# A change to a kernel

A Trainium2 kernel in raw Bass. Each change is traced through the code before it is run; then its result is given, and at the end why.

## The inputs

From the reference program:

~~~python
kernel_name = 'mk_seq_postln_d2_jaxref_r8_98fd07'
~~~

The reference program's inputs, by name, type and shape:

~~~text
L0_attn_hidden_states: float32 [1, 1024, 512]
L0_attn_w_q_down: float32 [512, 192]
L0_attn_w_q_up_nope: float32 [192, 4096]
L0_attn_w_q_up_rope: float32 [192, 2048]
L0_attn_w_kv_down: float32 [512, 64]
L0_attn_w_k_rope: float32 [512, 64]
L0_attn_w_uk: float32 [4096, 64]
L0_attn_w_uv: float32 [4096, 64]
L0_attn_w_out: float32 [4096, 512]
L0_ffn_W: float32 [512, 512]
L0_ffn_b: float32 [512]
L0_ffn_A: float32 [64, 512]
L0_ffn_B: float32 [512, 64]
L0_ffn_gate_w: float32 [4, 512]
L0_ffn_gate_b: float32 [4]
L1_attn_w_qkv: float32 [1536, 512]
L1_attn_q_ln_w: float32 [512]
L1_attn_q_ln_b: float32 [512]
L1_attn_k_ln_w: float32 [512]
L1_attn_k_ln_b: float32 [512]
L1_attn_w_out: float32 [512, 512]
L1_ffn_ln_w: float32 [512]
L1_ffn_gate_w: float32 [1792, 512]
L1_ffn_up_w: float32 [1792, 512]
L1_ffn_down_w: float32 [512, 1792]
~~~

## The kernel

This version passes the check below. Parts that the changes do not touch are left out, as marked.

~~~python
from contextlib import ExitStack
import numpy as np
import concourse.bass as bass
from concourse import mybir
F32 = mybir.dt.float32
F32R = mybir.dt.float32r
BF16 = mybir.dt.bfloat16
ACT = mybir.ActivationFunctionType
ALU = mybir.AluOpType
AX = mybir.AxisListType
P = 128
S = 1024
D = 512
ST = S // P
DK = D // P
# ... lines 16 to 20 left out
def rope_tables():
# ... lines 22 to 25 left out
    f = np.arange(S, dtype=np.float32)[None, :] * inv[:, None]
# ... lines 27 to 31 left out
    def sb(self, name, shape, dt=F32):
        return self.ctx.enter_context(self.nc.sbuf_tensor(name, shape, dt))
# ... lines 34 to 40 left out
def three(pe, out, terms, start=True, stop=True):
    for n, (l, r) in enumerate(terms):
        last = pe.matmul(out, l, r, start=start and n == 0, stop=stop and n == len(terms) - 1)
    return last
def stage_latent(nc, io, keep):
    with ExitStack() as ctx:
        al = Alloc(nc, ctx)
        xT_h = al.sb("xT_h", [P, DK, S], F32R)
        xT_l = al.sb("xT_l", [P, DK, S], F32R)
# ... lines 50 to 53 left out
        k_f = al.sb("k_f", [P, S])
        k_sw = al.sb("k_sw", [P, S])
        tr = [al.ps(f"tr{i}", [P, DK, P]) for i in range(2)]
        pj = [al.ps(f"pj{i}", [P, BANK]) for i in range(4)]
        pc = al.ps("pc", [P, ST, KVL])
        x_in, wd_in = [al.sem(f"a_x_in{n}") for n in range(2)], al.sem("a_wd_in")
# ... lines 60 to 65 left out
        with nc.Block() as block:
            @block.sync
            def _(sp):
                x = io["x"].rearrange("b (j p) d -> p (b j) d", p=P)
                for n in range(2):
                    sp.dma_start(keep.x[:, 4 * n:4 * n + 4, :], x[:, 4 * n:4 * n + 4, :]).then_inc(x_in[n], 16)
# ... lines 72 to 97 left out
            def _(pe):
                pe.wait_ge(const_ok, 8)
                for j in range(ST):
                    pe.wait_ge(x_in[j // 4], 16)
                    if j >= 2:
                        pe.wait_ge(xTl_ok, j - 1)
                    for k in range(DK):
                        last = pe.transpose(tr[j % 2][:, k, :], keep.x[:, j, k * P:(k + 1) * P], keep.ident[:])
                    last.then_inc(xT_ps, 1)
                pe.wait_ge(wdl_ok, 1)
                for n in range(2):
                    pe.wait_ge(xTl_ok, 4 * n + 4)
                    half = slice(n * BANK, (n + 1) * BANK)
                    for t, (c, m) in enumerate(tiles):
# ... lines 112 to 119 left out
                kv = slice(QL, QL + KVL)
                for j in range(ST):
                    cols = slice(j * P, (j + 1) * P)
# ... lines 123 to 129 left out
            def _(act):
                for j in range(ST):
                    act.wait_ge(xT_ps, j + 1)
                    act.copy(xT_h[:, :, j * P:(j + 1) * P], tr[j % 2][:]).then_inc(xTh_ok, 1)
                for n in range(2):
                    half = slice(n * BANK, (n + 1) * BANK)
                    act.wait_ge(proj_ps, 4 * n + 1)
                    act.copy(keep.cqa_h[:, half], pj[0][:]).then_inc(act_ev, 1)
                    act.wait_ge(proj_ps, 4 * n + 2)
                    act.copy(keep.cqb_hh[64:128, half], pj[1][0:64, :]).then_inc(done, 1)
                    act.copy(keep.cqb_hh[0:64, half], pj[1][0:64, :]).then_inc(act_ev, 1)
                    act.wait_ge(proj_ps, 4 * n + 3)
                    act.copy(k_f[0:64, half], pj[2][0:64, :]).then_inc(act_ev, 1)
                    act.wait_ge(act_ev, 4 * n + 3)
                    act.wait_ge(kf_ok, n + 1)
                    act.copy(keep.k_h[:, half], k_f[:, half]).then_inc(act_ev, 1)
                act.wait_ge(ckv_ps, 1)
                act.copy(keep.ckv[:], pc[:]).then_inc(done, 1)
            @block.vector
            def _(dve):
# ... lines 150 to 152 left out
                dve.tensor_tensor(wd_l[:], wd_f[:], wd_h[:].bitcast(F32), ALU.subtract).then_inc(wdl_ok, 1)
                for j in range(ST):
                    dve.wait_ge(xTh_ok, j + 1)
                    dve.tensor_tensor(xT_l[:, :, j * P:(j + 1) * P], tr[j % 2][:],
                                      xT_h[:, :, j * P:(j + 1) * P].bitcast(F32), ALU.subtract).then_inc(xTl_ok, 1)
                rope = slice(64, 128)
                for n in range(2):
                    half = slice(n * BANK, (n + 1) * BANK)
                    dve.wait_ge(act_ev, 4 * n + 1)
                    dve.tensor_tensor(keep.cqa_l[:, half], pj[0][:], keep.cqa_h[:, half].bitcast(F32),
                                      ALU.subtract).then_inc(dve_ev, 1)
                    dve.wait_ge(act_ev, 4 * n + 2)
                    dve.tensor_tensor(keep.cqb_l[0:64, half], pj[1][0:64, :], keep.cqb_hh[0:64, half].bitcast(F32),
                                      ALU.subtract).then_inc(dve_ev, 1)
# ... lines 167 to 173 left out
                    dve.tensor_tensor(keep.k_l[:, half], k_f[:, half], keep.k_h[:, half].bitcast(F32),
                                      ALU.subtract).then_inc(done, 1)
def stage_mla(nc, io, keep):
    with ExitStack() as ctx:
        al = Alloc(nc, ctx)
# ... lines 179 to 185 left out
        q_f = [al.sb(f"q_f{e}", [P, S]) for e in range(2)]
        q_sw = [al.sb(f"q_sw{e}", [P, S]) for e in range(2)]
        q_h = [al.sb(f"q_h{e}", [P, S], F32R) for e in range(2)]
        q_l = [al.sb(f"q_l{e}", [P, S], F32R) for e in range(2)]
        probs = [al.sb(f"probs{i}", [P, S]) for i in range(4)]
        stat = al.sb("stat", [P, 3, 4])
        pt = [al.sb(f"pt{g}", [P, 2, 4 * (g + 1), BANK]) for g in range(2)]
        ol_h, ol_l = al.sb("ol_h", [P, S], F32R), al.sb("ol_l", [P, S], F32R)
        wo_h, wo_l = al.sb("wo_h", [P, D], F32R), al.sb("wo_l", [P, D], F32R)
        sc = [al.ps(f"sc{i}", [P, S]) for i in range(2)]
        tb = [al.ps(f"tb{i}", [P, 4, P]) for i in range(2)]
        mb = [al.ps(f"mb{i}", [P, BANK]) for i in range(2)]
        names = ("wq_in wo_in scores negmax exp recip pnorm pt_ps pt_ev pv olat_h olat_l wt_ps wt_ev wlat_ps wlat_ev "
                 "wsplit qp qlat qdve qadd qh ql wo_ps wo_h wo_l op acc").split()
        (wq_in, wo_in, scores, negmax, exped, recip, pnorm, pt_ps, pt_ev, pv, olat_h, olat_l, wt_ps, wt_ev, wlat_ps,
# ... lines 201 to 209 left out
        def load_q(sp, r):
            cols = lambda w, c0, n, r0, r1: io[w][r0:r1, bass.ds(r * c0, n)]
            sp.dma_start(nope_a[:], cols("w_q_up_nope", 2 * DN, 2 * DN, 0, P)).then_inc(wq_in, 16)
            sp.dma_start(nope_b[:], cols("w_q_up_nope", 2 * DN, 2 * DN, P, QL)).then_inc(wq_in, 16)
            for w, r0, r1 in ((wa_f, 0, P), (wb_f, P, QL)):
                src = cols("w_q_up_rope", 2 * DR, 2 * DR, r0, r1)
                heads = w[:, 0:2 * P].rearrange("p (e c) -> p e c", e=2)
                swapped = w[:, 2 * P:3 * P].rearrange("p (e t f) -> p e t f", e=2, t=2)
                sp.dma_start(heads[:, :, KVL:P], src.rearrange("p (e c) -> p e c", e=2)).then_inc(wq_in, 16)
                halves = src.rearrange("p (e t f) -> p e t f", e=2, t=2)
                for t in range(2):
                    sp.dma_start(swapped[:, :, t, :], halves[:, :, 1 - t, :]).then_inc(wq_in, 16)
        def load_o(sp, r):
            rows = lambda w: io[w][bass.ds(r * 2 * DV, 2 * DV), :].rearrange("(e d) n -> d e n", e=2)
            sp.dma_start(wuv[:], rows("w_uv")).then_inc(wo_in, 16)
            sp.dma_start(wout[:], rows("w_out")).then_inc(wo_in, 16)
# ... lines 226 to 228 left out
        with nc.Block() as block:
# ... lines 230 to 247 left out
            def _(pe):
# ... lines 249 to 264 left out
                def queries(r, first):
                    pe.wait_ge(wsplit, 4 * r + 4)
                    for n in range(6):
                        t, half = n // 2, slice((n % 2) * BANK, (n % 2 + 1) * BANK)
# ... lines 269 to 274 left out
                        cols = slice(t * P, (t + 1) * P)
# ... lines 276 to 279 left out
                def score(p, n):
                    i, e = n // 2, n % 2
                    if n >= 2:
                        pe.wait_ge(exped, NS * p + n - 1)
# ... lines 284 to 286 left out
                    rows = slice(i * P, (i + 1) * P)
                    width = (i + 1) * P
                    for c0 in range(0, width, BANK):
                        w = min(BANK, width - c0)
                        keys = slice(c0, c0 + w)
                        diagonal = c0 + w == width
                        last = three(pe, sc[n % 2][:, keys], [
                            (q_h[e][:, rows], keep.k_h[:, keys]), (q_h[e][:, rows], keep.k_l[:, keys]),
                            (q_l[e][:, rows], keep.k_h[:, keys])], stop=not diagonal)
# ... lines 296 to 298 left out
                    last.then_inc(scores, 1)
                def turn(p, n):
                    pe.wait_ge(pnorm, NS * p + n + 1)
                    for g, (m, j0, nb) in enumerate(groups):
# ... lines 303 to 325 left out
                def out_tile(p, j, more):
# ... lines 327 to 339 left out
                    rows = slice(j * P, (j + 1) * P)
                    three(pe, mb[bank][:], [(ol_h[:, rows], wo_h[:]), (ol_h[:, rows], wo_l[:]),
                                            (ol_l[:, rows], wo_h[:])]).then_inc(op, 1)
# ... lines 343 to 373 left out
            def _(act):
                def weights(r):
                    act.wait_ge(wt_ps, r + 1)
                    act.copy(nope_t[:].rearrange("p e c -> p (e c)"), mb[0][:, 0:2 * QL]).then_inc(wt_ev, 1)
                def weights2(r):
                    act.wait_ge(wlat_ps, r + 1)
                    for w, m, c in ((wa_f, P, 0), (wb_f, 64, P)):
                        act.copy(w[:, 0:2 * P].rearrange("p (e c) -> p e c", e=2)[:, :, 0:KVL],
# ... lines 382 to 387 left out
                def split_queries(r):
                    for e in range(2):
                        act.wait_ge(qadd, 2 * r + e + 1)
                        act.copy(q_h[e][:], q_f[e][:]).then_inc(qh_ok, 1)
                def exp(p, n):
                    act.wait_ge(negmax, NS * p + n + 1)
                    w, s = (n // 2 + 1) * P, n % 4
                    act.activation(probs[s][:, 0:w], sc[n % 2][:, 0:w], ACT.Exp, bias=stat[:, 0, s:s + 1],
                                   accum_out=stat[:, 1, s:s + 1]).then_inc(exped, 1)
                def turned(p, n):
                    i, e = n // 2, n % 2
                    for g, (m, j0, nb) in enumerate(groups):
                        if m == n:
                            act.wait_ge(pt_ps, NG * p + g + 1)
                            act.copy(pt[i // 4][:, e, j0:j0 + nb, (i % 4) * P:(i % 4 + 1) * P],
                                     tb[g % 2][:, 0:nb, :]).then_inc(pt_ev, 1)
                def latent_out(p, g):
                    act.wait_ge(pv, 2 * p + g + 1)
                    from_one(act, op, 8 * p)
                    act.copy(ol_h[:, g * BANK:(g + 1) * BANK], mb[0][:]).then_inc(olat_h, 1)
                def pair(p, more):
# ... lines 409 to 425 left out
                    act.copy(wo_h[:], mb[1][:]).then_inc(woh_ok, 1)
# ... lines 427 to 436 left out
            def _(dve):
                def split_weights(r):
# ... lines 439 to 444 left out
                    dve.tensor_tensor(wa_l[:], wa_f[:], wa_h[:].bitcast(F32), ALU.subtract).then_inc(wsplit, 1)
                    dve.tensor_tensor(wb_hl[64:128, :], wb_f[:], wb_hl[0:64, :].bitcast(F32),
                                      ALU.subtract).then_inc(wsplit, 1)
                def rope_queries(r):
                    rope = slice(64, 128)
                    for n in range(6):
                        half = slice((n % 2) * BANK, (n % 2 + 1) * BANK)
# ... lines 452 to 456 left out
                        else:
                            for e in range(2):
                                rows = slice(64 * e, 64 * e + 64)
                                last = dve.scalar_tensor_tensor(
                                    out=q_sw[e][rope, half], in0=bank[rows, :], scalar=SCALE0,
                                    in1=keep.sin[rows, half], op0=ALU.mult, op1=ALU.mult)
                            last.then_inc(qdve, 1)
                def row_max(p, n):
                    dve.wait_ge(scores, NS * p + n + 1)
                    dve.tensor_reduce(stat[:, 0, n % 4:n % 4 + 1], sc[n % 2][:, 0:(n // 2 + 1) * P], AX.X, ALU.max,
                                      negate=True).then_inc(negmax, 1)
                def normalise(p, n):
                    s, w = n % 4, (n // 2 + 1) * P
                    dve.wait_ge(exped, NS * p + n + 1)
# ... lines 471 to 474 left out
                def latent_out(p, g):
                    dve.wait_ge(olat_h, 2 * p + g + 1)
                    half = slice(g * BANK, (g + 1) * BANK)
                    dve.tensor_tensor(ol_l[:, half], mb[0][:], ol_h[:, half].bitcast(F32), ALU.subtract).then_inc(olat_l, 1)
# ... lines 479 to 482 left out
                def pair(p, more):
# ... lines 484 to 495 left out
                    dve.tensor_tensor(wo_l[:], mb[1][:], wo_h[:].bitcast(F32), ALU.subtract).then_inc(wol_ok, 1)
# ... lines 497 to 508 left out
            def _(pool):
                def queries(r):
# ... lines 511 to 517 left out
                    for e in range(2):
                        pool.wait_ge(qh_ok, 2 * r + e + 1)
                        pool.tensor_tensor(q_l[e][:], q_f[e][:], q_h[e][:].bitcast(F32), ALU.subtract).then_inc(ql_ok, 1)
# ... lines 521 to 523 left out
class Norm:
# ... lines 525 to 544 left out
    def apply(self, dve, t, x):
        dve.tensor_scalar(x, x, self.mv[:, t, 0:1], self.rs[:, t:t + 1], ALU.subtract, ALU.mult).then_inc(self.x_ok, 1)
RANKS = (8, 16, 32, 64)
MR = RANKS[-1]
NR = len(RANKS)
# ... lines 550 to 552 left out
def stage_route(nc, io, keep):
    with ExitStack() as ctx:
        al = Alloc(nc, ctx)
# ... lines 556 to 560 left out
        xT_h, xT_l = al.sb("x1T_h", [P, DK, S], F32R), al.sb("x1T_l", [P, DK, S], F32R)
# ... lines 562 to 564 left out
        tr = [al.ps(f"c_tr{i}", [P, DK, P]) for i in range(2)]
# ... lines 566 to 569 left out
        w_in, b_in, tr_ps, tr_h, tr_l, ag_ps, ag_ev, route, biased, out_ps, out_ev = (
            al.sem("c_" + n) for n in names.split())
        jobs = [([w_f[:, t, k * P:(k + 1) * P] for k in range(DK)], (wT_h, wT_l), slice(t * P, (t + 1) * P)) for t in range(DK)]
        jobs += [([ag_f[:, k * P:(k + 1) * P] for k in range(DK)], (agT_h, agT_l), slice(0, MR + NR))]
        jobs += [([b_f[:, t, :] for t in range(DK)], (bT_h, bT_l), slice(0, P))]
        JX = len(jobs)
        jobs += [([keep.x[:, j, k * P:(k + 1) * P] for k in range(DK)], (xT_h, xT_l), slice(j * P, (j + 1) * P)) for j in range(ST)]
        JL = len(jobs)
        jobs += [([ag[:, 4 * n + t, 0:MR] for t in range(4)], (loT_h[:, 4 * n:4 * n + 4], loT_l[:, 4 * n:4 * n + 4]),
                  slice(0, P)) for n in range(2)]
        def shape(n):
            src, dst, cols = jobs[n]
            return src[0].shape[0], src[0].shape[1]
        with nc.Block() as block:
            @block.sync
            def _(sp):
# ... lines 586 to 592 left out
                for n, name in enumerate(("q_ln_w", "q_ln_b", "k_ln_w", "k_ln_b")):
                    sp.dma_start(keep.qk_ln[:, n, :], io["L1_attn_" + name].partition_broadcast(P)).then_inc(keep.ln_in, 16)
            @block.tensor
            def _(pe):
                def turn(n):
                    rows, cols = shape(n)
                    if n >= 2:
                        pe.wait_ge(tr_l, n - 1)
                    for b, src in enumerate(jobs[n][0]):
                        last = pe.transpose(tr[n % 2][0:cols, b, 0:rows], src, keep.ident[0:rows, 0:rows])
# ... lines 603 to 609 left out
                for n in range(2):
                    pe.wait_ge(tr_l, JX + 4 * n + 4)
                    for t in range(4):
                        cols = slice((4 * n + t) * P, (4 * n + t + 1) * P)
# ... lines 614 to 619 left out
                def ffn(j, start):
                    cols = slice(j * P, (j + 1) * P)
# ... lines 622 to 645 left out
            def _(act):
                def split(n):
                    rows, cols = shape(n)
                    act.wait_ge(tr_ps, n + 1)
                    dst = jobs[n][1][0]
                    act.copy(dst[:, :, jobs[n][2]], tr[n % 2][0:cols, :, 0:rows]).then_inc(tr_h, 1)
                for n in range(JX):
                    split(n)
                n1.root(act)
                for n in range(JX, JL):
                    split(n)
                for n in range(2):
                    act.wait_ge(ag_ps, n + 1)
                    act.copy(ag[:, 4 * n:4 * n + 4, :], pag[n][:]).then_inc(ag_ev, 1)
                for n in range(JL, JL + 2):
                    split(n)
                n2.root(act)
            @block.vector
            def _(dve):
                def split(n):
                    rows, cols = shape(n)
                    dst_h, dst_l = jobs[n][1]
                    dve.wait_ge(tr_h, n + 1)
                    dve.tensor_tensor(dst_l[:, :, jobs[n][2]], tr[n % 2][0:cols, :, 0:rows],
                                      dst_h[:, :, jobs[n][2]].bitcast(F32), ALU.subtract).then_inc(tr_l, 1)
# ... lines 671 to 673 left out
                for n in range(JX):
                    split(n)
                n1.inverse(dve)
                for j in range(ST):
                    n1.apply(dve, j, keep.x[:, j, :])
                    if j >= 1:
                        split(JX + j - 1)
                split(JL - 1)
                scores = ag[:, :, MR:MR + NR]
# ... lines 683 to 688 left out
                dve.tensor_reduce(top[:], scores, AX.X, ALU.max).then_inc(route, 1)
                dve.wait_ge(route, 2)
                dve.tensor_tensor(less[:], scores, top[:].unsqueeze(2).to_broadcast([P, ST, NR]), ALU.is_lt).then_inc(route, 1)
# ... lines 692 to 695 left out
                for r in range(1, NR):
                    c0, c1 = RANKS[r - 1], RANKS[r]
                    dve.tensor_tensor(ag[:, :, c0:c1], ag[:, :, c0:c1],
                                      less[:, :, r - 1:r].to_broadcast([P, ST, c1 - c0]), ALU.mult).then_inc(route, 1)
                for n in range(JL, JL + 2):
                    split(n)
# ... lines 702 to 717 left out
def stage_qkv(nc, io, keep):
    with ExitStack() as ctx:
        al = Alloc(nc, ctx)
        xT_h, xT_l = al.sb("x2T_h", [P, DK, S], F32R), al.sb("x2T_l", [P, DK, S], F32R)
        NW = 3 * D // P
        wT_h, wT_l = al.sb("wqkvT_h", [P, DK, 3 * D], F32R), al.sb("wqkvT_l", [P, DK, 3 * D], F32R)
        tr = [al.ps(f"d_tr{i}", [P, DK, P]) for i in range(2)]
# ... lines 725 to 727 left out
        tr_ps, tr_h, tr_l, out_ps, clip, scaled_q, scaled_k, done = (al.sem("d_" + n) for n in names.split())
        jobs = [([keep.x[:, j, k * P:(k + 1) * P] for k in range(DK)], xT_h, xT_l, slice(j * P, (j + 1) * P)) for j in range(ST)]
        jobs += [([keep.wqkv[:, t, k * P:(k + 1) * P] for k in range(DK)], wT_h, wT_l, slice(t * P, (t + 1) * P)) for t in range(NW)]
        order = [(j, c) for c in range(2) for j in range(ST)] + [(j, 2) for j in range(ST)]
        dest = (keep.q, keep.k, keep.v)
        with nc.Block() as block:
            @block.tensor
            def _(pe):
                pe.wait_ge(keep.wqkv_in, 16)
                for n, (src, h, l, cols) in enumerate(jobs):
                    if n >= 2:
                        pe.wait_ge(tr_l, n - 1)
                    for k in range(DK):
                        last = pe.transpose(tr[n % 2][:, k, :], src[k], keep.ident[:])
                    last.then_inc(tr_ps, 1)
                for n, (j, c) in enumerate(order):
# ... lines 744 to 747 left out
                    rows, cols = slice(j * P, (j + 1) * P), slice(c * D, (c + 1) * D)
                    terms = []
                    for k in range(DK):
                        terms += [(xT_h[:, k, rows], wT_h[:, k, cols]), (xT_l[:, k, rows], wT_h[:, k, cols]),
                                  (xT_h[:, k, rows], wT_l[:, k, cols])]
                    three(pe, po[n % 4][:], terms).then_inc(out_ps, 1)
            @block.scalar
            def _(act):
                for n, (src, h, l, cols) in enumerate(jobs):
                    act.wait_ge(tr_ps, n + 1)
                    act.copy(h[:, :, cols], tr[n % 2][:]).then_inc(tr_h, 1)
                nq.root(act)
            @block.vector
            def _(dve):
                for n, (src, h, l, cols) in enumerate(jobs):
                    dve.wait_ge(tr_h, n + 1)
                    dve.tensor_tensor(l[:, :, cols], tr[n % 2][:], h[:, :, cols].bitcast(F32), ALU.subtract).then_inc(tr_l, 1)
                for n, (j, c) in enumerate(order):
# ... lines 766 to 782 left out
                    dve.scalar_tensor_tensor(out=keep.q[:, j, :], in0=keep.qk_ln[:, 1, :], scalar=SCALE1,
                                             in1=keep.q[:, j, :], op0=ALU.mult, op1=ALU.add).then_inc(done, 1)
            @block.gpsimd
            def _(pool):
                pool.wait_ge(keep.ln_in, 64)
                for j in range(ST):
                    pool.wait_ge(nq.x_ok, j + 1)
                    pool.tensor_tensor(keep.k[:, j, :], keep.k[:, j, :], keep.qk_ln[:, 2, :], ALU.mult).then_inc(scaled_k, 1)
                for j in range(ST):
                    pool.wait_ge(scaled_k, j + 1)
                    pool.tensor_tensor(keep.k[:, j, :], keep.k[:, j, :], keep.qk_ln[:, 3, :], ALU.add).then_inc(done, 1)
H1 = 32
HG = 4
GROUPS = H1 // HG
EX = 16
def alibi_columns():
    m = np.arange(1, H1 + 1, dtype=np.float32) * np.float32(8.0 / H1)
    slope = np.float32(1.0) / np.power(np.float32(2.0), m)
    bits = slope.view(np.uint32)
    slope_h = ((bits + np.uint32(0x800)) & np.uint32(0xFFFFF000)).view(np.float32)
    slope_l = slope - slope_h
    q, k = (np.zeros((GROUPS, P, ST, HG, EX), np.float32) for _ in range(2))
    pos = (np.arange(ST)[None, :] * P + np.arange(P)[:, None]).astype(np.float32)[None, :, :, None]
    sh, sl = (x.reshape(GROUPS, 1, 1, HG) for x in (slope_h, slope_l))
    k[..., 0] = k[..., 1] = 1.0
    q[..., 2], q[..., 3], q[..., 4], q[..., 5] = sh, sl, -pos, -pos
    k[..., 2], k[..., 3], k[..., 4], k[..., 5] = pos, pos, sh, sl
    return q, k
CHUNKS = [(j, half) for half in range(2) for j in range(4 * (half + 1))]
M_STEPS = HG * ST
E_STEPS = HG * len(CHUNKS)
def m_step(n):
    return n % HG, ST - 1 - n // HG
def chunk_cols(c):
    j, half = CHUNKS[c]
    first = max(j * P, half * BANK)
    return first, (half + 1) * BANK - first
def alibi_order(with_m):
    order, m, m_cols, e_cols = [], 0, -3 * S, 0
    for c in range(len(CHUNKS)):
        for h in range(HG):
            while with_m and m < M_STEPS and m_cols <= e_cols:
                order.append(("m", m))
                m_cols += (m_step(m)[1] + 1) * P
                m += 1
            order.append(("e", HG * c + h))
            e_cols += chunk_cols(c)[1]
        if c >= 1:
            order.append(("pv", c - 1))
        if c == 7:
            order.append(("back", 0))
    order += [("m", n) for n in range(m, M_STEPS if with_m else 0)]
    return order + [("pv", len(CHUNKS) - 1)]
def stage_alibi(nc, io, keep):
# ... lines 837 to 857 stand in the diff
        ROWS = 16 * 2 * HG
        first_half = 4
# ... lines 860 to 866 stand in the diff
                    phase(i * 2 + u, u, True, True)
            phase(LAST - 1, 0, True, False)
            phase(LAST, 1, False, False)
        with nc.Block() as block:
            @block.sync
            def _(sp):
                def load(g):
                    for dst, src in ((qx, "alibi_q"), (kx, "alibi_k")):
                        sp.dma_start(dst[:, :, :, 0:EX].bitcast(F32), io[src][g]).then_inc(x_in, 16)
                def maxima(g, u, first=False):
                    sp.wait_ge(tr_free, 1 if first else 3 * g)
                    for h in range(HG):
                        for c in range(2):
                            src = (2 * h + c) * ST
                            sp.dma_start(qT[u][64 * (h % 2) + c:64 * (h % 2) + c + 1, h // 2, :].bitcast(F32),
                                         mT[src:src + ST, :].bitcast(F32)).then_inc(rows_in, 16)
                def phase(g, u, more):
                    maxima(g + 1, 1 - u)
                    if more:
                        sp.wait_ge(t_ps, 4 * g + 12)
                        load(g + 3)
                load(0)
                sp.wait_ge(t_ps, 4)
                load(1)
                maxima(0, 0, first=True)
                sp.wait_ge(t_ps, 8)
                load(2)
                with sp.Fori(0, 2) as i:
                    for u in range(2):
                        phase(i * 2 + u, u, True)
                for g in range(4, LAST):
                    phase(g, g % 2, g + 3 <= LAST)
            @block.tensor
            def _(pe):
                def build(g, u):
# ... lines 902 to 910 stand in the diff
                                                    keep.ident[:])
# ... lines 912 to 945 stand in the diff
                    last.then_inc(sE, 1)
                def values(g, u, c):
                    j, half = CHUNKS[c]
                    q0, w = chunk_cols(c)
                    pe.wait_ge(exped, E_STEPS * g + HG * (c + 1))
                    if c == 0:
                        pe.wait_ge(vx_ok, g + 1)
                    if c == first_half:
                        pe.wait_ge(oT_ok, 2 * g + 1)
                    for h in range(HG):
                        last = pe.matmul(pv[32 * h:32 * h + 32, q0 - half * BANK:q0 - half * BANK + w], vx[u][:, j, h, :],
                                         probs[c % RING][:, h, 0:w], start=(j == 0), stop=(j == 4 * half + 3))
                    last.then_inc(pv_ps, 1)
                def back(g, half, with_m):
                    pe.wait_ge(oT_ok, 2 * g + half + 1)
                    pe.wait_ge(tr_free, 3 * g + half + 1 + (half if with_m else 0))
                    for j in range(4):
                        last = pe.transpose(tr[:, j * P:(j + 1) * P], oT[half][:, j * P:(j + 1) * P], keep.ident[:])
                    last.then_inc(back_ps, 1)
                def phase(g, u, with_m, with_build):
                    for kind, n in alibi_order(with_m):
                        if kind == "m":
                            m(g + 1, 1 - u, n)
                        elif kind == "e":
                            e(g, u, n)
                        elif kind == "pv":
                            values(g, u, n)
                        else:
                            back(g, n, with_m)
                    if with_m:
                        pe.wait_ge(tr_free, 3 * g + 2)
                        maxima(g + 1)
                    if with_build:
                        pe.wait_ge(maxed, M_STEPS * (g + 2))
                        build(g + 2, u)
                    back(g, 1, with_m)
                build(0, 0)
                for n in range(M_STEPS):
                    m(0, 0, n)
                maxima(0)
                pe.wait_ge(maxed, M_STEPS)
                build(1, 1)
                phases(pe, phase)
            @block.scalar
            def _(act):
                def turned(g, u):
# ... lines 992 to 997 stand in the diff
                def phase(g, u, with_m, with_build):
                    for n in range(E_STEPS):
                        c, h = n // HG, n % HG
                        act.wait_ge(sE, E_STEPS * g + n + 1)
                        if h == 0 and c >= RING:
                            act.wait_ge(pv_ps, NC * g + c - RING + 1)
                        w = chunk_cols(c)[1]
                        act.activation(probs[c % RING][:, h, 0:w], se[n % 2][:, 0:w], ACT.Exp).then_inc(exped, 1)
                        if c == first_half + 1 and h == 0:
                            out(g, 0)
# ... lines 1008 to 1013 stand in the diff
            @block.vector
            def _(dve):
# ... lines 1016 to 1022 stand in the diff
                    dve.tensor_reduce(nmax[:, h, i:i + 1], sm[n % 2][:, 0:(i + 1) * P], AX.X, ALU.max,
                                      negate=True).then_inc(maxed, 1)
                def maxima(g, first=False):
# ... lines 1026 to 1033 stand in the diff
                    dve.tensor_copy(mT[:], tr[0:HG * 2 * ST, 0:P]).then_inc(tr_free, 1)
                def normalise(g, half):
                    dve.wait_ge(back_ps, 2 * g + half + 1)
                    byhead = tr[:].rearrange("p (j h c) -> p j h c", j=4, h=HG)
                    dve.reciprocal(rsum[:], byhead[:, :, :, HD1]).then_inc(recip, 1)
                    dve.wait_ge(recip, 2 * g + half + 1)
                    dve.tensor_tensor(cols(keep.attn, g, slice(4 * half, 4 * half + 4)), byhead[:, :, :, 0:HD1],
                                      rsum[:].unsqueeze(3).to_broadcast([P, 4, HG, HD1]), ALU.mult).then_inc(tr_free, 1)
                def phase(g, u, with_m, with_build):
                    for kind, n in alibi_order(with_m):
                        if kind == "m":
                            m(g + 1, n)
                        elif kind == "back":
                            normalise(g, n)
                    if with_m:
                        maxima(g + 1)
# ... lines 1050 to 1055 stand in the diff
                maxima(0, first=True)
                turned(1, 1)
                phases(dve, phase)
# ... lines 1059 to 1069 stand in the diff
                                       ALU.subtract).then_inc(built, 1)
                def values(g, u):
                    pool.tensor_copy(vx[u][:, :, :, 0:HD1], cols(keep.v, g)).then_inc(vx_ok, 1)
                group(0, 0)
                for u in range(2):
                    pool.memset(vx[u][:], 0.0).then_inc(ones, 1)
                    pool.wait_ge(ones, 2 * u + 1)
                    pool.memset(vx[u][:, :, :, HD1:HD1 + 1], 1.0).then_inc(ones, 1)
                    pool.wait_ge(ones, 2 * u + 2)
                    values(u, u)
                pool.wait_ge(t_ps, 4)
                group(1, 1)
                with pool.Fori(1, GROUPS // 2) as i:
                    for u in range(2):
                        g = i * 2 + u
                        pool.wait_ge(t_ps, 4 * g)
                        group(g, u)
                        pool.wait_ge(pv_ps, NC * (g - 1))
                        values(g, u)
IM = 1792
IT = IM // P
def stage_gated(nc, io, keep, upto=9):
    with ExitStack() as ctx:
        al = Alloc(nc, ctx)
        xT_h, xT_l = al.sb("x3T_h", [P, DK, S], F32R), al.sb("x3T_l", [P, DK, S], F32R)
        RING = 3
        gT, uT, dT = (al.sb(n, [P, IT, D]) for n in ("gT", "uT", "dT"))
        lnw = al.sb("lnw", [P, D])
        ms, m2 = al.sb("ms", [P, ST]), al.sb("m2", [P, ST])
        n3, n4 = Norm(al, "n3", ST), Norm(al, "n4", ST)
        nr = Norm(al, "nr", ST)
        names = "wo_in ln_in w_in tr_ps tr_h tr_l wt_ps wt_act wt_dve out_ps out_ev nx ms"
        wo_in, ln_in, w_in, tr_ps, tr_h, tr_l, wt_ps, wt_act, wt_dve, out_ps, out_ev, nx, ms_ok = (
            al.sem("g_" + n) for n in names.split())
        w_ins = [al.sem(f"g_w_in{i}") for i in range(RING)]
        tr_src = keep.attn
        with ExitStack() as c1:
            a1 = Alloc(nc, c1)
            wo_f = a1.sb("wo_f", [P, DK, D])
            woT_h, woT_l = a1.sb("woT_h", [P, DK, D], F32R), a1.sb("woT_l", [P, DK, D], F32R)
            stage = a1.sb("w_stage", [P, RING, 3, D])
            tr = [a1.ps(f"g_tr{i}", [P, DK, P]) for i in range(4)]
            po = [a1.ps(f"g_po{i}", [P, D]) for i in range(4)]
            jobs = [([wo_f[:, t, k * P:(k + 1) * P] for k in range(DK)], woT_h, woT_l, slice(t * P, (t + 1) * P)) for t in range(DK)]
            jobs += [([keep.attn[:, j, k * P:(k + 1) * P] for k in range(DK)], xT_h, xT_l, slice(j * P, (j + 1) * P)) for j in range(ST)]
            JX = len(jobs)
            jobs += [([keep.attn[:, j, k * P:(k + 1) * P] for k in range(DK)], xT_h, xT_l, slice(j * P, (j + 1) * P)) for j in range(ST)]
            wjobs = [(t, c) for t in range(IT) for c in range(3)]
            with nc.Block() as block:
                @block.sync
                def _(sp):
                    sp.dma_start(wo_f[:], io["L1_attn_w_out"].rearrange("(t p) n -> p t n", p=P)).then_inc(wo_in, 16)
                    sp.dma_start(lnw[:], io["L1_ffn_ln_w"].partition_broadcast(P)).then_inc(ln_in, 16)
                    for t in range(IT):
                        if t >= RING:
                            sp.wait_ge(wt_ps, 3 * (t - RING) + 3)
                        r = slice(t * P, (t + 1) * P)
                        sp.dma_start(stage[:, t % RING, 0, :], io["L1_ffn_gate_w"][r, :]).then_inc(w_ins[t % RING], 16)
                        sp.dma_start(stage[:, t % RING, 1, :], io["L1_ffn_up_w"][r, :]).then_inc(w_ins[t % RING], 16)
                        sp.dma_start(stage[:, t % RING, 2, :].rearrange("p (k c) -> p k c", k=DK),
                                     io["L1_ffn_down_w"][:, r].rearrange("(k p) c -> p k c", p=P)).then_inc(w_ins[t % RING], 16)
                @block.tensor
                def _(pe):
                    def turn(n):
                        if n >= 2:
                            pe.wait_ge(tr_l, n - 1)
                        for k, src in enumerate(jobs[n][0]):
                            last = pe.transpose(tr[n % 2][:, k, :], src, keep.ident[:])
                        last.then_inc(tr_ps, 1)
                    def turn_weight(m):
# ... lines 1140 to 1144 left out
                        for k in range(DK):
                            last = pe.transpose(tr[2 + m % 2][:, k, :], stage[:, t % RING, c, k * P:(k + 1) * P], keep.ident[:])
# ... lines 1147 to 1150 left out
                    for j in range(ST):
# ... lines 1152 to 1154 left out
                        rows = slice(j * P, (j + 1) * P)
                        terms = []
                        for k in range(DK):
                            terms += [(xT_h[:, k, rows], woT_h[:, k, :]), (xT_l[:, k, rows], woT_h[:, k, :]),
                                      (xT_h[:, k, rows], woT_l[:, k, :])]
# ... lines 1160 to 1166 left out
                def _(act):
                    def split(n):
                        act.wait_ge(tr_ps, n + 1)
                        act.copy(jobs[n][1][:, :, jobs[n][3]], tr[n % 2][:]).then_inc(tr_h, 1)
                    for n in range(JX):
                        split(n)
                    for m in range(0, len(wjobs), 2):
                        t, c = wjobs[m]
                        act.wait_ge(wt_ps, m + 1)
                        act.copy((gT, uT, dT)[c][:, t, :], tr[2][:].rearrange("p k c -> p (k c)")).then_inc(wt_act, 1)
# ... lines 1177 to 1179 left out
                    for n in range(JX, len(jobs)):
                        split(n)
                @block.vector
                def _(dve):
                    def split(n):
                        dve.wait_ge(tr_h, n + 1)
                        h, l, cols = jobs[n][1:]
                        dve.tensor_tensor(l[:, :, cols], tr[n % 2][:], h[:, :, cols].bitcast(F32), ALU.subtract).then_inc(tr_l, 1)
                    for n in range(JX):
                        split(n)
# ... lines 1190 to 1195 left out
                    def weight(m):
                        t, c = wjobs[m]
                        dve.wait_ge(wt_ps, m + 1)
                        dve.tensor_copy((gT, uT, dT)[c][:, t, :], tr[3][:].rearrange("p k c -> p (k c)")).then_inc(wt_dve, 1)
# ... lines 1200 to 1219 left out
                    for n in range(JX, len(jobs)):
                        split(n)
# ... lines 1222 to 1224 left out
        wh, wl, gu, ex_ok, den_ok, rec_ok, sil_ok, af_ok, ah_ok, al_ok, down, fin = (al.sem("h_" + n) for n in names.split())
# ... lines 1226 to 1234 left out
        with nc.Block() as block:
# ... lines 1236 to 1245 left out
            def _(pe):
                def down_part(n, u, first, last):
                    pe.wait_ge(ah_ok, n + 1)
                    pe.wait_ge(al_ok, n + 1)
                    for j in range(4):
                        rows = slice(j * P, (j + 1) * P)
                        end = three(pe, pd[j][:], [(a_h[u][:, rows], w_h[u][2][:]), (a_l[u][:, rows], w_h[u][2][:]),
                                                   (a_h[u][:, rows], w_l[u][2][:])], start=first, stop=last)
                    end.then_inc(down, 1)
                def make(half):
                    def step(base, n, t, u):
                        first, cols = isinstance(t, int) and t == 0, slice(half * BANK, (half + 1) * BANK)
# ... lines 1258 to 1261 left out
                        for c, dst in ((0, pg[u]), (1, pu[u])):
                            terms = []
                            for k in range(DK):
                                b = slice(k * P, (k + 1) * P)
# ... lines 1266 to 1278 left out
            def _(act):
                def step(base, n, t, u):
                    if not (isinstance(n, int) and n < 2):
                        act.wait_ge(down, n - 1)
                    for c, w in enumerate((gT, uT, dT)):
                        src = w[:, t, :] if isinstance(t, int) else w[:, bass.ds(t, 1), :].rearrange("p o c -> p (o c)")
                        act.copy(w_h[u][c][:], src).then_inc(wh, 1)
# ... lines 1286 to 1290 left out
                    act.copy(a_h[u][:], act_f[:]).then_inc(ah_ok, 1)
# ... lines 1292 to 1295 left out
            def _(pool):
                def step(base, n, t, u):
                    if not (isinstance(n, int) and n < 2):
                        pool.wait_ge(down, n - 1)
                    for c, w in enumerate((gT, uT, dT)):
                        src = w[:, t, :] if isinstance(t, int) else w[:, bass.ds(t, 1), :].rearrange("p o c -> p (o c)")
                        pool.wait_ge(wh, 3 * n + c + 1)
                        pool.tensor_tensor(w_l[u][c][:], src, w_h[u][c][:].bitcast(F32), ALU.subtract).then_inc(wl, 1)
# ... lines 1304 to 1306 left out
            def _(dve):
                def step(base, n, t, u):
# ... lines 1309 to 1318 left out
                    dve.tensor_tensor(a_l[u][:], act_f[:], a_h[u][:].bitcast(F32), ALU.subtract).then_inc(al_ok, 1)
# ... lines 1320 to 1333 left out
def program(nc, io, out, upto=9):
    with ExitStack() as ctx:
        al = Alloc(nc, ctx)
        keep = Kept()
        keep.x = al.sb("x_tok", [P, ST, D])
        keep.ident, keep.ident_b = al.sb("ident", [P, P]), al.sb("ident_b", [P, P], BF16)
        keep.mask, keep.mask_t = al.sb("mask", [P, P], BF16), al.sb("mask_t", [P, P], BF16)
        with ExitStack() as layer0:
            a0 = Alloc(nc, layer0)
            keep.cos, keep.sin = a0.sb("cos", [P, S]), a0.sb("sin", [P, S])
            keep.cqa_h, keep.cqa_l = a0.sb("cqa_h", [P, S], F32R), a0.sb("cqa_l", [P, S], F32R)
            keep.cqb_hh, keep.cqb_l = a0.sb("cqb_hh", [P, S], F32R), a0.sb("cqb_l", [64, S], F32R)
            keep.k_h, keep.k_l = a0.sb("k_h", [P, S], F32R), a0.sb("k_l", [P, S], F32R)
# ... lines 1347 to 1375 left out
_NAMES = {n.split("_", 2)[2] if n.startswith("L0_attn") else n: n for n in [
# ... lines 1377 to 1387 left out
def kernel(**inputs):
# ... lines 1389 to 1392 left out
    io = {n: nc.dram_tensor(f"in_{n}", a.shape, mybir.dt.from_np(a.dtype), kind="ExternalInput").ap()
          for n, a in arrays.items()}
    out = nc.dram_tensor("out_0_dram", (1, S, D), F32, kind="ExternalOutput").ap()
# ... lines 1396 to 1398 left out
~~~

## The check

Each version is built for the chip and then run in the instruction-level simulator with its race detector on. The run must end, and the outputs must be finite and agree with the reference within bounds. A version can fail by a data race, a semaphore race, a deadlock, NaN or inf, wrong values, a read of memory that it has not written, or a refusal by the build. The simulator fills memory that was never written with NaN and refuses most reads of bytes that still belong to an earlier tile.

## Change 1, to the kernel above

~~~diff
--- before.py
+++ after.py
@@ -837,21 +837,22 @@
     with ExitStack() as ctx:
         al = Alloc(nc, ctx)
         qx, kx = al.sb("qx", [P, ST, HG, 64], F32R), al.sb("kx", [P, ST, HG, 64], F32R)
-        qT, kT = ([al.sb(f"{n}T{u}", [P, 2, S], F32R) for u in range(2)] for n in "qk")
+        qT = [al.sb(f"qT{u}", [P, 2, S], F32R) for u in range(2)]
+        kT = [al.sb(f"kT{u}", [P, HG, S], F32R) for u in range(2)]
         vx = [al.sb(f"vx{u}", [P, ST, HG, 32]) for u in range(2)]
         RING = 3
         probs = [al.sb(f"l1_probs{i}", [P, HG, BANK]) for i in range(RING)]
         nmax, nmax_h = al.sb("nmax", [P, HG, ST]), al.sb("nmax_h", [P, HG, ST], F32R)
-        nmax_hl = al.sb("nmax_hl", [P, HG, 2, ST])
+        nmax_hl = al.sb("nmax_hl", [P, 2, HG, 2, ST])
         mT = al.sb("mT", [HG * 2 * ST, P], F32R)
         oT = [al.sb(f"oT{half}", [P, BANK]) for half in range(2)]
         rsum = al.sb("rsum", [P, 4, HG])
         sm = [al.ps(f"l1_sm{i}", [P, S]) for i in range(2)]
         se = [al.ps(f"l1_se{i}", [P, BANK]) for i in range(2)]
         pv, tr = al.ps("l1_pv", [P, BANK]), al.ps("l1_tr", [P, BANK])
-        names = ("x_in ones built vx_ok t_ps qT_ok kT_ok scores maxed nmaxh split rows_ps rows_in sE exped pv_ps oT_ok "
+        names = ("x_in ones zeros built vx_ok t_ps qT_ok kT_ok scores maxed nmaxh split rows_ps rows_in sE exped pv_ps oT_ok "
                  "back recip tr_free")
-        (x_in, ones, built, vx_ok, t_ps, qT_ok, kT_ok, scores, maxed, nmaxh_ok, split, rows_ps, rows_in, sE, exped, pv_ps,
+        (x_in, ones, zeros, built, vx_ok, t_ps, qT_ok, kT_ok, scores, maxed, nmaxh_ok, split, rows_ps, rows_in, sE, exped, pv_ps,
          oT_ok, back_ps, recip, tr_free) = (al.sem("e_" + n) for n in names.split())
         NC, LAST = len(CHUNKS), GROUPS - 1
         BUILT = 6
@@ -860,7 +861,7 @@
         def cols(w, g, j=slice(None)):
             return w[:, j, bass.ds(g * (HG * HD1), HG * HD1)].rearrange("p j (h c) -> p j h c", h=HG)
         def rows(h):
-            return slice(64 * (h % 2), 64 * (h % 2) + 64), h // 2
+            return slice(64 * (h % 2), 64 * (h % 2) + 64)
         def phases(eng, phase):
             with eng.Fori(0, (GROUPS - 2) // 2) as i:
                 for u in range(2):
@@ -902,9 +903,9 @@
                     pe.wait_ge(x_in, 32 * g + 32)
                     pe.wait_ge(built, BUILT * g + BUILT)
                     for b in range(2):
-                        for slot, (src, free) in enumerate(((kx, kT_ok), (qx, qT_ok))):
+                        for slot, (src, free, count) in enumerate(((kx, kT_ok, 4 * g + 2), (qx, qT_ok, 2 * g + 1))):
                             if b == 1:
-                                pe.wait_ge(free, 2 * g + 1)
+                                pe.wait_ge(free, count)
                             for j in range(ST):
                                 last = pe.transpose(sm[slot][:, j * P:(j + 1) * P],
                                                     src[:, j, 2 * b:2 * b + 2, :].rearrange("p h c -> p (h c)").bitcast(F32),
@@ -912,34 +913,32 @@
                             last.then_inc(t_ps, 1)
                 def m(g, u, n):
                     h, i = m_step(n)
-                    r, b = rows(h)
                     if n < 2:
-                        pe.wait_ge(kT_ok, 2 * g + 2)
+                        pe.wait_ge(kT_ok, 4 * g + 4)
                         pe.wait_ge(qT_ok, 2 * g + 2)
                     else:
                         pe.wait_ge(maxed, M_STEPS * g + n - 1)
                     width = (i + 1) * P
                     for c0 in range(0, width, BANK):
                         c1 = min(width, c0 + BANK)
-                        pe.matmul(sm[n % 2][:, c0:c1], qT[u][r, b, i * P:(i + 1) * P], kT[u][r, b, c0:c1],
+                        pe.matmul(sm[n % 2][:, c0:c1], qT[u][:, h // 2, i * P:(i + 1) * P], kT[u][:, h, c0:c1],
                                   start=True, stop=c1 < width)
                     pe.matmul(sm[n % 2][:, width - P:width], keep.ident_b[:], keep.mask[:],
                               start=False, stop=True).then_inc(scores, 1)
                 def maxima(g):
                     pe.wait_ge(split, g + 1)
-                    pe.transpose(tr[0:HG * 2 * ST, 0:P], nmax_hl[:].rearrange("p h c i -> p (h c i)"),
+                    pe.transpose(tr[:, 0:P], nmax_hl[:].rearrange("p z h c i -> p (z h c i)"),
                                  keep.ident[:]).then_inc(rows_ps, 1)
                 def e(g, u, n):
                     c, h = n // HG, n % HG
                     j, half = CHUNKS[c]
-                    r, b = rows(h)
                     q0, w = chunk_cols(c)
                     if n == 0:
                         pe.wait_ge(rows_in, ROWS * g + ROWS)
                     if n >= 2:
                         pe.wait_ge(exped, E_STEPS * g + n - 1)
                     diagonal = q0 == j * P
-                    last = pe.matmul(se[n % 2][:, 0:w], kT[u][r, b, j * P:(j + 1) * P], qT[u][r, b, q0:q0 + w],
+                    last = pe.matmul(se[n % 2][:, 0:w], kT[u][:, h, j * P:(j + 1) * P], qT[u][:, h // 2, q0:q0 + w],
                                      start=True, stop=not diagonal)
                     if diagonal:
                         last = pe.matmul(se[n % 2][:, 0:P], keep.ident_b[:], keep.mask_t[:], start=False, stop=True)
@@ -992,6 +991,8 @@
                     for b in range(2):
                         act.wait_ge(t_ps, 4 * g + 2 * b + 2)
                         act.copy(qT[u][:, b, :], sm[1][:]).then_inc(qT_ok, 1)
+                        r = rows(2 * b + 1)
+                        act.copy(kT[u][r, 2 * b + 1, :], sm[0][r, :]).then_inc(kT_ok, 1)
                 def out(g, half):
                     act.wait_ge(pv_ps, NC * g + (NC if half else first_half))
                     act.copy(oT[half][:], pv[:]).then_inc(oT_ok, 1)
@@ -1008,6 +1009,7 @@
                     out(g, 1)
                     if with_build:
                         turned(g + 2, u)
+                act.wait_ge(zeros, 2)
                 turned(0, 0)
                 turned(1, 1)
                 phases(act, phase)
@@ -1016,7 +1018,8 @@
                 def turned(g, u):
                     for b in range(2):
                         dve.wait_ge(t_ps, 4 * g + 2 * b + 1)
-                        dve.tensor_copy(kT[u][:, b, :], sm[0][:]).then_inc(kT_ok, 1)
+                        r = rows(2 * b)
+                        dve.tensor_copy(kT[u][r, 2 * b, :], sm[0][r, :]).then_inc(kT_ok, 1)
                 def m(g, n):
                     h, i = m_step(n)
                     dve.wait_ge(scores, M_STEPS * g + n + 1)
@@ -1026,8 +1029,8 @@
                     dve.wait_ge(maxed, M_STEPS * (g + 1))
                     dve.tensor_copy(nmax_h[:], nmax[:]).then_inc(nmaxh_ok, 1)
                     dve.wait_ge(nmaxh_ok, g + 1)
-                    dve.tensor_copy(nmax_hl[:, :, 0, :], nmax_h[:].bitcast(F32))
-                    dve.tensor_tensor(nmax_hl[:, :, 1, :], nmax[:], nmax_h[:].bitcast(F32), ALU.subtract).then_inc(split, 1)
+                    dve.tensor_copy(nmax_hl[:, 0, :, 0, :], nmax_h[:].bitcast(F32))
+                    dve.tensor_tensor(nmax_hl[:, 0, :, 1, :], nmax[:], nmax_h[:].bitcast(F32), ALU.subtract).then_inc(split, 1)
                     if not first:
                         dve.wait_ge(rows_in, ROWS * g)
                     dve.wait_ge(rows_ps, g + 1)
@@ -1050,6 +1053,10 @@
                     if with_build:
                         turned(g + 2, u)
                     normalise(g, 1)
+                for u in range(2):
+                    dve.memset(kT[u][:].bitcast(F32), 0.0).then_inc(zeros, 1)
+                dve.memset(nmax_hl[:], 0.0).then_inc(zeros, 1)
+                dve.wait_ge(zeros, 3)
                 turned(0, 0)
                 for n in range(M_STEPS):
                     m(0, n)
@@ -1059,11 +1066,11 @@
             @block.gpsimd
             def _(pool):
                 def group(g, u):
+                    pool.tensor_copy(qx[:, :, :, 32:48], cols(keep.q, g)).then_inc(built, 1)
+                    pool.tensor_copy(kx[:, :, :, 48:64], cols(keep.k, g)).then_inc(built, 1)
                     pool.tensor_copy(qx[:, :, :, 16:32], cols(keep.q, g)).then_inc(built, 1)
-                    pool.tensor_copy(qx[:, :, :, 32:48], cols(keep.q, g)).then_inc(built, 1)
+                    pool.wait_ge(built, BUILT * g + 2)
                     pool.tensor_copy(kx[:, :, :, 16:32], cols(keep.k, g)).then_inc(built, 1)
-                    pool.tensor_copy(kx[:, :, :, 48:64], cols(keep.k, g)).then_inc(built, 1)
-                    pool.wait_ge(built, BUILT * g + 4)
                     pool.tensor_tensor(qx[:, :, :, 48:64], cols(keep.q, g), qx[:, :, :, 32:48].bitcast(F32),
                                        ALU.subtract).then_inc(built, 1)
                     pool.tensor_tensor(kx[:, :, :, 32:48], cols(keep.k, g), kx[:, :, :, 48:64].bitcast(F32),
~~~

### Trace

**Step 1. Hunks in order.**
- Allocation: `kT[u]` grows from `[P, 2, S]` to `[P, HG, S]`, `nmax_hl` becomes `[P, 2, HG, 2, ST]`, and a semaphore `zeros` is added.
- `rows(h)` returns only the partition slice.
- PE `build`: the wait on `kT_ok` becomes `4 * g + 2`; that on `qT_ok` stays `2 * g + 1`.
- PE `m`: `kT_ok` wait `4 * g + 4`; operands span 128 partitions, k indexed by `h`, q by `h // 2`.
- PE `maxima`: transpose of 128 columns into `tr[:, 0:P]`. PE `e`: full-partition operands.
- ACT `turned`: an added copy from `sm[0]` rows 64-127 into `kT`; `act.wait_ge(zeros, 2)` before the first use.
- DVE: `turned` copies rows 0-63 only; `maxima` writes plane 0; three memsets are added.
- Pool `group`: copies reordered, wait `BUILT * g + 2` placed before the fourth copy.

**Step 2. Names.** Does the unpacking still match? `zeros` stands after `ones` in both the string and the tuple. The users of `rows` are the new calls in ACT and DVE `turned`; `m` and `e` dropped theirs. The names `r` and `b` do not survive in either PE body. This closes.

**Step 3. Zero-padded product.** The transpose of `src[:, j, 2*b:2*b+2, :]` puts head 2b in rows 0-63 and head 2b+1 in rows 64-127. DVE writes `kT[u][0:64, 0]` and `[0:64, 2]`. ACT writes `kT[u][64:128, 1]` and `[64:128, 3]`. The complementary halves keep the memset zero through all eight groups, since no line writes them again. For h=3, `m` multiplies `qT[u][:, 1]`, holding heads 2 and 3, by `kT[u][:, 3]`, whose rows 0-63 are zero. Only head 3 contributes. Could the other head's q rows hold NaN? ACT copies all 128 rows of `sm[1]`, whose source columns come from the DMA (0-15) and Pool (16-63), so they are finite.

**Step 4. The max rows.** SP writes `qT` rows 0, 1, 64, 65. `m` now reads both halves, so does it meet those writes? SP's `maxima(g)` waits `tr_free >= 3*g` (1 at first). The counts are 1 after `maxima(0)`, 2 after `normalise(0, 0)`, 3 after `maxima(1)`. DVE's `maxima(1)` waits `maxed >= 64`, hence every `m` of group 1 is finished. `e` reads both heads' rows after `rows_in >= 128*g + 128`; eight DMAs of 16 make exactly 128. Ordered.

**Step 5. `kT_ok` counts.** Each group adds four. Group 0: PE performs b=0 and asks for 2 before b=1 overwrites `sm[0]`. ACT and DVE can add only their b=0 increments by then, because b=1 needs `t_ps >= 3` and `4`, which PE has not issued. So 2 means both copies. `m(0)` at n=0 and n=1 asks for 4, covering all. Group 1 starts at 4: build asks 6, m asks 8. Group 7: base 28, 30, then 32. Before `build(g+1)`, PE has passed the full wait of group g, so no earlier increment is outstanding. `sm[0]` cannot be overwritten under ACT's late copy.

**Step 6. Collision in `sm[0]`.** DVE and ACT may read its banks together. DVE uses partitions 0-63 and ACT 64-127. The Trainium skill page "PSUM — Partial Sum Buffer" says engines collide only on the same bank and 32-partition quadrant; these quadrants differ. PE meanwhile writes `sm[1]`, separate banks, until step 5's wait. The f32 PSUM reads at start partition 64 match the destination start 64.

**Step 7. Old `kT` readers.** For group 2 in buffer 0, ACT waits `t_ps >= 10` and DVE waits `>= 9`. Those transposes follow every `e(0, ...)` on PE, and the skill's tensor-engine page gives matmuls completion in program order. Both writers are behind the readers.

**Step 8. Initialisation.** DVE memsets kT0, kT1 and `nmax_hl`, giving 1, 2, 3. ACT waits 2; DVE is a strict FIFO with sole increments, so both kT buffers are covered. DVE waits 3 before its own copies and before `nmax_hl` is written. The memsets use 4-byte views in SBUF, legal for DVE. `kT` is bitcast for a zero fill; zero needs no rounding.

**Step 9. `nmax_hl` transpose.** 2·4·2·8 = 128 columns, output 128×128 f32 in one bank. Plane z=0 occupies columns 0-63 in `(h c i)` order, so `tr[0:64]` retains the former layout and `mT` is right. Plane 1 is zero from the memset. Newly written `tr` rows 64-127 could overlay a back transpose: PE waits `tr_free >= 3*g + 2`, after `normalise(g, 0)`; `back(g, 1)` waits `3*g + 3`, after the mT copy. In the last phase `with_m` is false and no maxima occurs. Closed.

**Step 10. Pool order.** Group 0: qx 32:48 →1, kx 48:64 →2, qx 16:32 →3, wait 2, kx 16:32 →4, two subtractions →6. The subtractions read products of instructions 1 and 2. Could value 2 come from instructions 1 and 3? Each core takes instructions in order and an instruction completes only when all cores have, so 2 completes no later than 3. The third copy writes no bytes the subtractions use. Group 1 waits 8, base 6. PE still waits `6*g + 6`. Sources and destinations share partitions.

**Step 11. Deadlock.** ACT `turned(g+2)` follows `out(g, 1)`, which needs PE's last `values`; PE issues that before `build`. DVE `turned` follows `maxima(g+1)`, whose transpose also precedes `build`. PE's b=1 wait therefore finds both engines free to come. At start ACT's wait on `zeros` needs only DVE's memsets.

**Step 12. Space.** Growth is 16 KiB for `kT` plus 256 B. The stage now holds qx/kx 16, qT 16, kT 32, vx 8, probs 24, oT 4, and about 1.5 KiB small. With x, q, k, v and attn at 80 and constants about 1.25, that is near 183 KiB; `qk_ln` would add 8, giving about 191. `wqkv`, if still held, adds 24 and would exceed 208. Its scope is in left-out lines 1347-1375, so the total cannot be formed.

**Step 13. Weighing.** No ordering, value or legality fault appears. The riskiest new access is ACT's read of `sm[0]` rows 64-127, closed by `pe.wait_ge(free, count)` with `4 * g + 2` and by disjoint quadrants. The residual risk is space. The forecast is a pass.

Verdict before the run: it passes the check (chance of passing: 80 in 100).

### Result

The version passed the check.

## Why change 1 passed

A near version failed with a data race:

~~~text
RaceCondition: Serialization hazard (Pool instruction with Q7 core 4 writing SBUF partitions 64-79 then Pool instruction with Q7 core 0 writing SBUF partitions 64-79): the earlier instruction is Pool instruction #108 and engine Pool is only synchronized with Pool instructions through #106 when the current instruction issues; two Q7 cores both reading, or both writing, the same 16 SBUF partitions at the same time can corrupt data and hang the Pool engine (seen on trn2 hardware). Make the Pool engine wait for the earlier instruction's completion before it issues the current one.
Earlier instruction:
[cut]
~~~

From that version to this one (the hunks that bear on the fault; 4 others are left out):

~~~diff
--- before.py
+++ after.py
@@ -915,6 +915,4 @@
                     h, i = m_step(n)
                     if n < 2:
-                        if n == 0:
-                            pe.wait_ge(zeros, 2 * HG)
                         pe.wait_ge(kT_ok, 4 * g + 4)
                         pe.wait_ge(qT_ok, 2 * g + 2)
@@ -1012,4 +1010,5 @@
                     if with_build:
                         turned(g + 2, u)
+                act.wait_ge(zeros, 2)
                 turned(0, 0)
                 turned(1, 1)
@@ -1055,4 +1054,8 @@
                         turned(g + 2, u)
                     normalise(g, 1)
+                for u in range(2):
+                    dve.memset(kT[u][:].bitcast(F32), 0.0).then_inc(zeros, 1)
+                dve.memset(nmax_hl[:], 0.0).then_inc(zeros, 1)
+                dve.wait_ge(zeros, 3)
                 turned(0, 0)
                 for n in range(M_STEPS):
@@ -1076,7 +1079,4 @@
                     pool.tensor_copy(vx[u][:, :, :, 0:HD1], cols(keep.v, g)).then_inc(vx_ok, 1)
                 group(0, 0)
-                for u in range(2):
-                    for h in range(HG):
-                        pool.memset(kT[u][rows(h + 1), h, :].bitcast(F32), 0.0).then_inc(zeros, 1)
                 for u in range(2):
                     pool.memset(vx[u][:], 0.0).then_inc(ones, 1)
~~~

The new layout needs the unused half of each `kT[u][:, h, :]` zeroed, and the choice of engine for that fill is where the near version broke. The near version filled the halves on Pool with `pool.memset(kT[u][rows(h + 1), h, :].bitcast(F32), 0.0)`. For h = 0 the operand starts at partition 64, so core 0 writes partitions 64-79. In an instruction that starts at partition 0 and spans 128 partitions, core 4 writes those partitions.

The message reports core 4, then core 0, on 64-79, with Pool synchronized only through #106. The likely pair is the closing `kx` subtraction of `group(0, 0)` (#108) and the first `kT` memset. The rule comes from the message: two Q7 cores must not write the same 16 partitions without a completion wait between them. The skill agrees that consecutive Pool instructions are not a barrier between cores.

This version fills whole buffers on the Vector engine with `dve.memset(kT[u][:].bitcast(F32), 0.0)`. Every printed Pool operand now starts at partition 0 and spans all 128, so each core keeps its own partitions. The moved fill is ordered by `act.wait_ge(zeros, 2)` for ACT's copies and `dve.wait_ge(zeros, 3)` for the Vector engine's own. PE's `4 * g + 2` and `4 * g + 4` waits cover both halves of `kT`.

The trace in hindsight. The forecast was right. Steps 5 and 8 decided it: four `kT_ok` increments per group, and the zero fill ordered before both writers. Step 10 ordered the Pool copies and noted matching partitions, but never asked whether Pool instructions begin at different partitions, which is the hazard the near version met. Step 12 rested on left-out lines: its 183 and 191 KiB recount correctly, and `wqkv` would have made about 215. The pass settles that the build found room. The simulator reported nothing against step 6's disjoint quadrants; the chip was not run.

To carry over. When a partial-partition fill is added to a Pool queue that also runs 128-partition instructions, compare the start partitions: a start of 64 beside a start of 0 gives partitions 64-79 to different cores and needs a completion wait. If the fill moves to another engine, check that the waits of every later writer move with it.
